# A change to a kernel

A Trainium2 kernel in raw Bass. Each change is traced through the code before it is run; then its result is given, and at the end why.

## The inputs

From the reference program:

~~~python
kernel_name = 'mk_gnn_preln_d2_gnn_r32_c5fe02'
~~~

The reference program's inputs, by name, type and shape:

~~~text
x: float32 [3125, 128]
src: int32 [50000]
dst: int32 [50000]
L0_gnn_W: float32 [128, 128]
L0_gnn_b: float32 [128]
L1_gnn_W_in: float32 [128, 128]
L1_gnn_b_in: float32 [128]
L1_gnn_W1: float32 [128, 256]
L1_gnn_b1: float32 [256]
L1_gnn_W2: float32 [256, 128]
L1_gnn_b2: float32 [128]
L1_gnn_clearance: float32 [1]
~~~

## The kernel

This version passes the check below. Parts that the changes do not touch are left out, as marked.

~~~python
from contextlib import ExitStack
import concourse.bass as bass
from concourse import mybir
ALU = mybir.AluOpType
ACT = mybir.ActivationFunctionType
AX = mybir.AxisListType
F32 = mybir.dt.float32
F16 = mybir.dt.float16
I32 = mybir.dt.int32
P = 128
STEPS = 12
DT = 6.0 / STEPS
EPS = 1e-5
LN_SCALE = 2.0 ** 11
J = 7
CH = 512
GROUPS = 26
STEPS_1 = 8
STEPS_2 = GROUPS // 2
CLASSES = 32
TILES = (4, 3, 4, 3, 4, 3, 4)
ds = bass.ds
def wait(eng, sem, value):
    if not (isinstance(value, int) and value <= 0):
        eng.wait_ge(sem, value)
class Chain:
    def __init__(self, eng, sem, base=0):
        self.eng, self.sem, self.base, self.n = eng, sem, base, 0
# ... lines 29 to 32 left out
def graph_layers_kernel(nc, x, src, dst, W0, b0, W_in, b_in, W1, b1, W2, b2, clearance, out):
    N, D = x.shape
    E = src.shape[0]
    HID = W1.shape[1]
    KT = sum(TILES)
    EC = 2 * STEPS_1 * GROUPS
    WJ = 448
    NP = J * WJ
    WC = NP // CLASSES
    NCH = len(TILES)
    PW = KT * 2 * D
    K0 = [sum(TILES[:c]) for c in range(NCH)]
    assert E <= P * EC and D == P and WC <= P and CLASSES * WC == NP and N <= NP and HID == 2 * D and NP <= KT * P and KT * P - NP < P
    rdeg_dram = nc.dram_tensor("rdeg_scratch", [NP], F32, kind="Internal").ap()
    w_max_dram = nc.dram_tensor("w_max_scratch", [P * 3], F32, kind="Internal").ap()
    x_dram = nc.dram_tensor("x_scratch", [P, KT * D], F32, kind="Internal").ap()
    x1_dram = nc.dram_tensor("x1_scratch", [P, KT * D], F32, kind="Internal").ap()
    def pieces(c):
        for tile in range(K0[c], K0[c] + TILES[c]):
            for j in range(CLASSES):
                first = WC * j
                stop = first + -(-(N - j) // CLASSES)
                lo, hi = max(first, tile * P), min(stop, (tile + 1) * P)
                if lo < hi:
                    yield j + CLASSES * (lo - first), hi - lo, lo - tile * P, tile
    PIECES = [list(pieces(c)) for c in range(NCH)]
    def piece_rows(dram, piece):
        row, n, _, _ = piece
        return dram[ds(row, n, CLASSES), :]
    def piece_tile(tiles, piece):
        _, n, p, tile = piece
        return tiles[p:p + n, tile, :]
    with ExitStack() as ctx:
        def sb(name, shape, dt=F32):
            return ctx.enter_context(nc.sbuf_tensor(name, shape, dt))
        def sem(name):
            return ctx.enter_context(nc.semaphore(name))
        adj = sb("adj", [P, KT * NP], F16)
        parts = sb("parts", [P, 2 * PW], F16)
        state = sb("state", [P, KT * P])
        rdeg = sb("rdeg", [P, NP])
        agg = sb("agg", [P, CH])
        work = sb("work", [P, 6 * CH])
# ... lines 76 to 79 left out
        ident = sb("ident", [P, P])
        ident_f16 = sb("ident_f16", [P, P], F16)
        b1_col = sb("b1_col", [P, 2])
        decay = sb("decay", [P, 2])
        bound = sb("bound", [P, STEPS + 1])
        scale = sb("scale", [P, STEPS + 1])
        unscale = sb("unscale", [P, STEPS + 1])
# ... lines 87 to 91 left out
        stat = sb("stat", [P, 8, 4])
        overflow = sb("overflow", [P, 1], I32)
        psum = ctx.enter_context(nc.psum_tensor("psum", [P, 8, CH], F32))
# ... lines 95 to 103 left out
        def pairs(v, n):
            return v.rearrange("p (u n t) -> p u n t", n=n, t=2)
# ... lines 106 to 178 left out
            sem("s_hi0"), sem("s_lo0"), sem("s_cn"))
        s_wm, s_wmout, s_wmall = sem("s_wm"), sem("s_wmout"), sem("s_wmall")
        s_soh, s_moh, s_mused, s_bankfree = sem("s_soh"), sem("s_moh"), sem("s_mused"), sem("s_bankfree")
        N_XLOADS = sum(len(p) for p in PIECES)
        N_WLOADS = 9
        N_EDGES = 4
        PAD_SRC = -CLASSES * P * (KT + 1)
# ... lines 186 to 193 left out
        FLAGB = 4
        DEG = ps[J][:, 0:WJ]
        BANK_CLASSES = (5, 5, 5, 5, 4, 4, 4)
# ... lines 197 to 201 left out
        with nc.Block() as block:
            @block.sync
            def _(sp):
                sp.wait_ge(s_fill, 2)
                for dram, tile in ((src, src_i), (dst, dst_i)):
                    for part, rows_of_part in edge_rows(dram, tile):
                        sp.dma_start(rows_of_part, part).then_inc(s_edges, 16)
                sp.dma_start(w0_f32, W0).then_inc(s_w, 16)
                sp.dma_start(w_in, W_in).then_inc(s_w, 16)
                sp.dma_start(w1_f32, W1).then_inc(s_w, 16)
                sp.dma_start(w2_f32, W2.rearrange("(h p) n -> p h n", p=P)).then_inc(s_w, 16)
                for row, dram in ((b0_row, b0), (b2_row, b2), (b_in_row, b_in)):
                    sp.dma_start(row, dram.rearrange("(a n) -> a n", a=1).broadcast_to([P, D])).then_inc(s_w, 16)
                with nc.allow_non_contiguous_dma("bias columns"):
                    sp.dma_start(b1_col[:, :], b1.rearrange("(h p) -> p h", p=P)).then_inc(s_w, 16)
                    sp.dma_start(decay[:, 0:1], clearance.rearrange("(a n) -> a n", a=1).broadcast_to([P, 1])).then_inc(s_w, 16)
                sp.wait_ge(s_fill, 3)
                for c in range(0, NCH, 2):
                    for piece in PIECES[c]:
                        sp.dma_start(piece_tile(x_all, piece), piece_rows(x, piece)).then_inc(s_xall, 16)
                sp.wait_ge(s_xall, 16 * N_XLOADS)
                sp.dma_start(x_dram[:, :], parts[:, 0:PW].bitcast(F32)).then_inc(s_xkept, 16)
                sp.wait_ge(s_wm, 7)
                with nc.allow_non_contiguous_dma("three words a partition"):
                    sp.dma_start(w_max_dram.rearrange("(p c) -> p c", c=3), w_max[:, 6:9]).then_inc(s_wmout, 16)
                sp.wait_ge(s_wmout, 16)
                sp.dma_start(w_max_all, w_max_dram.rearrange("(a n) -> a n", a=1).broadcast_to([P, 3 * P]))\
                    .then_inc(s_wmall, 16)
            @block.gpsimd
            def _(pool):
                pool.memset(src_i, PAD_SRC).then_inc(s_fill, 1)
                pool.memset(dst_i, 0).then_inc(s_fill, 1)
                pool.memset(parts[:, 0:PW].bitcast(F32), 0.0).then_inc(s_fill, 1)
                pool.memset(one_column, 0.0).then_inc(s_fill, 1)
                pool.iota(pairs(iota2, P)[:, 0, :, :], [[1, P], [0, 2]], base=0, channel_multiplier=0,
                          allow_small_or_imprecise_dtypes=True).then_inc(s_iota, 1)
                pool.memset(ident[:, :], 0.0).then_inc(s_id, 1)
                pool.memset(tri, 1.0).then_inc(s_id, 1)
                pool.wait_ge(s_id, 2)
                pool.affine_select(out=ident[:, :], in_=ident[:, :], compare_op=ALU.not_equal, fill=1.0, base=0,
                                   pattern=[[-1, P]], channel_multiplier=1).then_inc(s_const, 1)
                pool.affine_select(out=tri, in_=tri, compare_op=ALU.is_ge, fill=0.0, base=-1,
                                   pattern=[[1, P]], channel_multiplier=-1).then_inc(s_tri, 1)
                pool.wait_ge(s_fill, 4)
                pool.memset(one_column[:, P:P + 1], 1.0).then_inc(s_zero, 1)
                pool.memset(zeros, 0.0).then_inc(s_zero, 1)
                pool.memset(all_ones, 1.0).then_inc(s_zero, 1)
# ... lines 249 to 315 left out
            def _(dve):
# ... lines 317 to 320 left out
                RE = 1.5 * 2.0 ** 23
# ... lines 322 to 358 left out
                def row_one_hots(i, rank, u, ring, s_row, s_used, uses):
                    wait(dve, s_used, (i - len(ring) + 1) * uses)
                    nc.vector.tensor_tensor(pairs(ring[i % len(ring)], P), over_places(rank[:, i * u:(i + 1) * u], P),
                                            iota_over(u // 2, P), ALU.is_equal).then_inc(s_row, 1)
# ... lines 363 to 374 left out
                for g, (_, lo, hi) in enumerate(RANK1):
                    dve.wait_ge(p_rankc, g + 1)
                    for i in range(lo, hi):
                        row_one_hots(i, rank1, U1, row_oh1, p_row, p_used, USES1)
                nc.vector.tensor_reduce(rank_max[:, 0:1], rank1, AX.X, ALU.max).then_inc(s_flag, 1)
                link(nc.vector.tensor_scalar(decay[:, 1:2], decay[:, 0:1], 0.0, -1.0, ALU.max, ALU.mult))
                link(nc.vector.tensor_scalar(stat[:, 0, 0:1], decay[:, 1:2], DT, 1.0, ALU.mult, ALU.add))
                link(nc.vector.tensor_scalar(stat[:, 0, 1:2], stat[:, 0, 0:1], -1.0, None, ALU.mult))
                link(nc.vector.tensor_tensor(stat[:, 0, 0:1], stat[:, 0, 0:1], stat[:, 0, 1:2], ALU.max))
                link(nc.vector.memset(bound[:, 0:1], 1.0))
                for t in range(STEPS):
                    link(nc.vector.tensor_scalar(bound[:, t + 1:t + 2], bound[:, t:t + 1], stat[:, 0, 0:1], DT,
# ... lines 387 to 572 left out
            def _(sp):
                with overflowed(sp):
                    sp.wait_ge(g_fill, 2)
                    for dram, tile in ((src, src_g), (dst, dst_g)):
                        for part, rows_of_part in edge_rows(dram, tile):
                            sp.dma_start(rows_of_part, part).then_inc(g_edges, 16)
            @block.gpsimd
            def _(pool):
                with overflowed(pool):
                    pool.memset(src_g, PAD_SRC).then_inc(g_fill, 1)
                    pool.memset(dst_g, 0).then_inc(g_fill, 1)
                    pool.memset(one_column_g, 0.0).then_inc(g_ones, 1)
                    pool.wait_ge(g_ones, 1)
                    pool.memset(one_column_g[:, P:P + 1], 1.0).then_inc(g_ones, 1)
                    pool.iota(iota_dst, [[1, NP]], base=-(NP // 2), channel_multiplier=0,
                              allow_small_or_imprecise_dtypes=True).then_inc(g_iota, 1)
                    pool.iota(iota_g, [[1, P]], base=0, channel_multiplier=0,
                              allow_small_or_imprecise_dtypes=True).then_inc(g_iota, 1)
            @block.vector
            def _(dve):
                with overflowed(dve):
                    link = Chain(dve, g_edge_f)
                    dve.wait_ge(g_edges, 64)
                    dve.wait_ge(g_iota, 2)
                    for whole, pos in ((src_g, src_f), (dst_g, dst_f)):
                        link(nc.vector.tensor_scalar(class_g, whole, CLASSES - 1, None, ALU.bitwise_and))
                        link(nc.vector.scalar_tensor_tensor(pos, class_g, float(CLASSES * WC - 1), whole,
                                                            ALU.mult, ALU.add))
                        link(nc.vector.tensor_scalar(pos, pos, 1.0 / CLASSES, None, ALU.mult))
                    link(nc.vector.tensor_scalar(dst_f, dst_f, float(-(NP // 2)), None, ALU.add))
                    dve.sem_inc(s_evac, 1)
                    with dve.Fori(0, KT) as k:
                        with dve.Fori(0, EC) as c:
                            n = k * EC + c
                            dve.wait_ge(s_ohused, n + 1)
                            nc.vector.tensor_scalar(onehot_dst[:, ds((n % 2) * NP, NP)], iota_dst,
                                                    dst_f[:, ds(c, 1)], None, ALU.is_equal)
                            nc.vector.tensor_scalar(onehot_src[:, ds((n % 2) * P, P)], iota_g, src_f[:, ds(c, 1)],
                                                    None, ALU.is_equal).then_inc(s_oh, 1)
                        dve.wait_ge(s_oh, (k + 1) * EC)
                        nc.vector.tensor_scalar(src_f, src_f, float(-P), None, ALU.add).then_inc(s_rel, 1)
                        dve.wait_ge(s_rel, k + 1)
                        dve.wait_ge(s_ohused, 2 + (k + 1) * EC)
                        for i in range(J):
                            last = nc.vector.tensor_copy(adj[:, ds(k * NP + WJ * i, WJ)], ps[i][:, 0:WJ])
                        last.then_inc(s_evac, 1)
            @block.tensor
            def _(pe):
                with overflowed(pe):
                    pe.sem_inc(s_ohused, 2)
                    def products(k, c, start, stop):
                        n = k * EC + c
                        pe.wait_ge(s_oh, n + 1)
                        for i in range(J):
                            last = nc.tensor.matmul(ps[i][:, 0:WJ], onehot_src[:, ds((n % 2) * P, P)],
                                                    onehot_dst[:, ds((n % 2) * NP + WJ * i, WJ)], start=start, stop=stop)
                        last.then_inc(s_ohused, 1)
                        return last
                    with pe.Fori(0, KT) as k:
                        pe.wait_ge(s_evac, k + 1)
                        products(k, 0, True, False)
                        with pe.Fori(1, EC - 1) as c:
                            products(k, c, False, False)
                        products(k, EC - 1, False, True)
                    pe.wait_ge(s_evac, KT + 1)
                    pe.wait_ge(g_ones, 2)
                    nc.tensor.matmul(DEG, one_column_g[:, 0:P], adj[:, 0:WJ], start=True, stop=False)
                    with pe.Fori(0, KT) as k:
                        for j in range(J):
                            nc.tensor.matmul(DEG, one_column_g[:, P - j:2 * P - j], adj[:, ds(k * NP + j * WJ, WJ)],
                                             start=False, stop=False)
                    nc.tensor.matmul(DEG, one_column_g[:, 0:P], adj[:, 0:WJ], start=False, stop=True)
        LAST = STEPS - 1
# ... lines 646 to 649 left out
        diff = work[:, 5 * CH:6 * CH]
        x_buf, normed, squares, pre_buf, x1_buf, lnt_buf = hid[0], hid[1], work[:, 3 * CH:4 * CH], work[:, 4 * CH:5 * CH], diff, work[:, 0:CH]
        x1_all = parts[:, 0:PW].bitcast(F32)
        rdeg_rows = rdeg[0:J, 0:WJ]
        def cols(c):
            return slice(K0[c] * P, min((K0[c] + TILES[c]) * P, NP))
        def width(c):
            return min(TILES[c] * P, NP - K0[c] * P)
        def nodes(c):
            return TILES[c] * D
        def tiles_of(region, c):
            return region[:, K0[c] * D:(K0[c] + TILES[c]) * D]
        def half_tiles(t, c, h):
            v = parts[:, (t % 2) * PW + K0[c] * 2 * D:(t % 2) * PW + (K0[c] + TILES[c]) * 2 * D]
            return v.rearrange("p (a h d) -> p a h d", a=TILES[c], h=2)[:, :, h, :]
        def by_tile(v, c):
            return v.rearrange("p (a d) -> p a d", a=TILES[c])
        def row_over(row, c):
            return row.rearrange("p (o d) -> p o d", o=1).broadcast_to([P, TILES[c], D])
        HALVES = ((0, 0), (1, 0), (0, 1))
        s_degmax, s_rdeg, s_rdegout, s_rdegall = sem("s_degmax"), sem("s_rdeg"), sem("s_rdegout"), sem("s_rdegall")
        u_agg, u_sum, u_y, u_xin, u_add, u_x1, u_x1out, u_mean = (
            sem("u_agg"), sem("u_sum"), sem("u_y"), sem("u_xin"), sem("u_add"), sem("u_x1"), sem("u_x1out"), sem("u_mean"))
        u_sq, u_var, u_root, u_cf, u_inv, u_ln, u_lnt, u_lntc, u_in, u_pre, u_st, u_hi, u_lo = (
            sem("u_sq"), sem("u_var"), sem("u_root"), sem("u_cf"), sem("u_inv"), sem("u_ln"), sem("u_lnt"),
            sem("u_lntc"), sem("u_in"), sem("u_pre"), sem("u_st"), sem("u_hi"), sem("u_lo"))
        (t_agg, t_aggs, t_ahi, t_alo, t_hid, t_gelu, t_hhi, t_hlo, t_out, t_pre, t_tanh, t_cs, t_state, t_shi,
         t_parts, t_x1, t_fin, t_store) = (
            sem("t_agg"), sem("t_aggs"), sem("t_ahi"), sem("t_alo"), sem("t_hid"), sem("t_gelu"), sem("t_hhi"),
            sem("t_hlo"), sem("t_out"), sem("t_pre"), sem("t_tanh"), sem("t_cs"), sem("t_state"), sem("t_shi"),
            sem("t_parts"), sem("t_x1"), sem("t_fin"), sem("t_store"))
        Y, LNT, INB = ps[6], ps[7], ps[5]
        HIDB, OUTB = (ps[2], ps[3]), ps[4]
        def bank_of(n):
            return ps[n % 2]
        with nc.Block() as block:
            @block.sync
            def _(sp):
                for c in range(NCH):
                    wait(sp, u_add, c)
                    sp.dma_start(x_buf[:, 0:nodes(c)], tiles_of(x_dram, c)).then_inc(u_xin, 16)
                    if c == 0:
                        sp.wait_ge(s_rdeg, 1)
                        sp.dma_start(rdeg_dram.rearrange("(j m) -> j m", j=J), rdeg_rows).then_inc(s_rdegout, 16)
                        sp.wait_ge(s_rdegout, 16)
                        sp.dma_start(rdeg[:, :], rdeg_dram.rearrange("(a n) -> a n", a=1).broadcast_to([P, NP]))\
                            .then_inc(s_rdegall, 16)
                    sp.wait_ge(u_x1, c + 1)
                    sp.dma_start(tiles_of(x1_dram, c), x1_buf[:, 0:nodes(c)]).then_inc(u_x1out, 16)
                sp.wait_ge(u_x1out, 16 * NCH)
                sp.wait_ge(t_agg, LAST * NCH)
                sp.dma_start(x1_all, x1_dram[:, :]).then_inc(t_x1, 16)
                n = 0
                for c in range(NCH):
                    sp.wait_ge(t_fin, c + 1)
                    for piece in PIECES[c]:
                        sp.dma_start(piece_rows(out, piece), piece_tile(x1_all.rearrange("p (k d) -> p k d", k=KT), piece))\
                            .then_inc(t_store, 16)
                        n += 1
                sp.wait_ge(t_store, 16 * n)
            @block.tensor
            def _(pe):
                def aggregate(n, t, c, before=None, after=None, tiles=range(KT)):
                    for k in tiles:
                        if before is not None:
                            before(k)
                        for h in range(2):
                            at = (t % 2) * PW + (2 * k + h) * D
                            last = nc.tensor.matmul(bank_of(n)[:, 0:width(c)], parts[:, at:at + D],
                                                    adj[:, k * NP + cols(c).start:k * NP + cols(c).stop],
                                                    start=(k == 0 and h == 0), stop=(k == KT - 1 and h == 1))
                        if after is not None:
                            after(k)
                    return last
                def product(c):
                    pe.wait_ge(u_sum, c + 1)
                    wait(pe, u_x1, c)
                    for i in range(TILES[c]):
                        last = nc.tensor.matmul(Y[:, i * D:(i + 1) * D], agg[:, i * P:(i + 1) * P], w0t,
                                                start=True, stop=True)
                    last.then_inc(u_y, 1)
                def normed_to_features(c):
                    pe.wait_ge(u_ln, c + 1)
                    wait(pe, u_lntc, c)
                    for i in range(TILES[c]):
                        last = nc.tensor.transpose(LNT[:, i * P:(i + 1) * P], normed[:, i * D:(i + 1) * D], ident[:, :])
                    last.then_inc(u_lnt, 1)
                def input_product(c):
                    pe.wait_ge(u_lntc, c + 1)
                    wait(pe, u_pre, c)
                    for i in range(TILES[c]):
                        last = nc.tensor.matmul(INB[:, i * D:(i + 1) * D], lnt_buf[:, i * P:(i + 1) * P], w_in,
                                                start=True, stop=True)
                    last.then_inc(u_in, 1)
                for c in range(NCH):
                    def after(k, c=c):
                        if c >= 1 and k == 2:
                            product(c - 1)
                        if c >= 2 and k == 4:
                            normed_to_features(c - 2)
                        if c >= 2 and k == 10:
                            input_product(c - 2)
                    wait(pe, u_sum, c - 1)
                    aggregate(c, 1, c, after=after).then_inc(u_agg, 1)
                def project_up(n, c):
                    pe.wait_ge(t_alo, n + 1)
                    wait(pe, t_gelu, 2 * n)
                    for half in range(2):
                        for i, (hw, ha) in enumerate(HALVES):
                            last = nc.tensor.matmul(HIDB[half][:, 0:width(c)], w1_half[hw][:, half * P:(half + 1) * P],
                                                    agg_half[ha][:, 0:width(c)], start=(i == 0), stop=(i == 2))
                        last.then_inc(t_hid, 1)
                def project_down(n, c):
                    wait(pe, t_pre, n)
                    pe.wait_ge(t_hlo, 2 * n + 2)
                    for a in range(TILES[c]):
                        for half in range(2):
                            for i, (hw, ha) in enumerate(HALVES):
                                last = nc.tensor.matmul(OUTB[:, a * D:(a + 1) * D], hid_half[half][ha][:, a * P:(a + 1) * P],
                                                        w2_half[hw][:, half, :], start=(half == 0 and i == 0),
                                                        stop=(half == 1 and i == 2))
                    last.then_inc(t_out, 1)
                EARLY, LATE = range(K0[NCH - 1]), range(K0[NCH - 1], KT)
                def state_halves(t, c):
                    if t == 0:
                        pe.wait_ge(u_lo, c + 1)
                    else:
                        pe.wait_ge(t_parts, (t - 1) * NCH + c + 1)
                HOOKS = {2: ((4, project_up, 0), (10, project_up, 1), (14, project_down, 0), (23, project_down, 1)),
                         3: ((8, project_up, 2), (20, project_down, 2)),
                         4: ((5, project_up, 3), (19, project_down, 3)),
                         5: ((5, project_up, 4), (19, project_down, 4)),
                         6: ((5, project_up, 5), (16, project_down, 5))}
                for t in range(STEPS):
                    n0 = t * NCH
                    def first(k, t=t):
                        if k in K0:
                            state_halves(t, K0.index(k))
# ... lines 788 to 813 left out
                    state_halves(t, NCH - 1)
                    for c in range(2):
                        aggregate(NCH + n0 + c, t, c, tiles=LATE).then_inc(t_agg, 1)
                    for c in range(2, NCH):
                        n = n0 + c
                        def after(k, n0=n0, c=c):
                            for tile, part_of, chunk in HOOKS[c]:
                                if k == tile:
                                    part_of(n0 + chunk, chunk)
                        pe.wait_ge(t_aggs, n - 1)
                        aggregate(NCH + n, t, c, None, after).then_inc(t_agg, 1)
                project_up(STEPS * NCH - 1, NCH - 1)
                project_down(STEPS * NCH - 1, NCH - 1)
            @block.scalar
            def _(act):
                def features(c):
                    act.wait_ge(u_lnt, c + 1)
                    wait(act, u_in, c)
                    nc.scalar.activation(lnt_buf[:, 0:nodes(c)], LNT[:, 0:nodes(c)], ACT.Copy).then_inc(u_lntc, 1)
                def variance(c):
                    act.wait_ge(u_mean, c + 1)
                    for i in range(TILES[c]):
                        ins = nc.scalar.activation(squares[:, i * D:(i + 1) * D], x1_buf[:, i * D:(i + 1) * D], ACT.Square,
                                                   bias=stat[:, 1, i:i + 1], accum_out=stat[:, 2, i:i + 1])
                    ins.then_inc(u_sq, 1)
                    act.wait_ge(u_sq, c + 1)
                    nc.scalar.activation(stat[:, 3, 0:TILES[c]], stat[:, 2, 0:TILES[c]], ACT.Copy, scale=1.0 / D,
                                         bias=EPS).then_inc(u_var, 1)
                    act.wait_ge(u_var, c + 1)
                    nc.scalar.activation(stat[:, 4, 0:TILES[c]], stat[:, 3, 0:TILES[c]], ACT.Sqrt).then_inc(u_root, 1)
                def normalize(c):
                    act.wait_ge(u_inv, c + 1)
                    wait(act, u_lnt, c)
                    for i in range(TILES[c]):
                        ins = nc.scalar.activation(normed[:, i * D:(i + 1) * D], x1_buf[:, i * D:(i + 1) * D], ACT.Relu,
                                                   scale=stat[:, 5, i:i + 1], bias=stat[:, 6, i:i + 1])
                    ins.then_inc(u_ln, 1)
                def first_state(c):
                    act.wait_ge(u_pre, c + 1)
                    nc.scalar.activation(tiles_of(state, c), pre_buf[:, 0:nodes(c)], ACT.Tanh).then_inc(u_st, 1)
                for c in range(NCH):
                    if c >= 1:
                        features(c - 1)
                    variance(c)
                    if c >= 1:
                        first_state(c - 1)
                    normalize(c)
                features(NCH - 1)
                first_state(NCH - 1)
                def gelu(t, c):
                    n = t * NCH + c
                    for half in range(2):
                        act.wait_ge(t_hid, 2 * n + 1 + half)
                        wait(act, t_hlo, 2 * n - 1 + half)
                        nc.scalar.activation(hid[half][:, 0:width(c)], HIDB[half][:, 0:width(c)], ACT.Gelu,
                                             bias=b1_col[:, half:half + 1], scale=gelu_scale[:, t:t + 1]).then_inc(t_gelu, 1)
                def tanh(t, c):
                    act.wait_ge(t_pre, t * NCH + c + 1)
                    nc.scalar.activation(diff[:, 0:nodes(c)], diff[:, 0:nodes(c)], ACT.Tanh).then_inc(t_tanh, 1)
                for t in range(STEPS):
                    gelu(t, 0)
                    gelu(t, 1)
                    tanh(t, 0)
                    for c in range(2, NCH - 1):
                        tanh(t, c - 1)
                        gelu(t, c)
                    tanh(t, NCH - 2)
                    gelu(t, NCH - 1)
                    tanh(t, NCH - 1)
            @block.vector
            def _(dve):
                def residual(c):
# ... lines 886 to 896 left out
                    nc.vector.tensor_tensor(by_tile(x1_buf[:, 0:n], c), by_tile(x1_buf[:, 0:n], c), row_over(b0_row, c),
                                            ALU.add).then_inc(u_x1, 1)
                    dve.wait_ge(u_x1, c + 1)
                    link(nc.vector.tensor_reduce(stat[:, 0, 0:TILES[c]], by_tile(x1_buf[:, 0:n], c), AX.X, ALU.add))
                    nc.vector.tensor_scalar(stat[:, 1, 0:TILES[c]], stat[:, 0, 0:TILES[c]], -1.0 / D, None, ALU.mult)\
                        .then_inc(u_mean, 1)
                def add_bias(c):
                    dve.wait_ge(u_in, c + 1)
                    wait(dve, u_st, c)
                    nc.vector.tensor_tensor(by_tile(pre_buf[:, 0:nodes(c)], c), by_tile(INB[:, 0:nodes(c)], c),
                                            row_over(b_in_row, c), ALU.add).then_inc(u_pre, 1)
                def inverse_root(c):
                    neg_mean, var, root, inv, shift, tmp = (stat[:, i, 0:TILES[c]] for i in (1, 3, 4, 5, 6, 7))
                    dve.wait_ge(u_root, c + 1)
                    link(nc.vector.reciprocal(inv, root))
                    link(nc.vector.tensor_tensor(tmp, var, inv, ALU.mult))
                    link(nc.vector.tensor_tensor(tmp, root, tmp, ALU.add))
                    link(nc.vector.tensor_scalar(tmp, tmp, 0.5, None, ALU.mult))
                    link(nc.vector.reciprocal(inv, tmp))
                    nc.vector.tensor_tensor(shift, neg_mean, inv, ALU.mult).then_inc(u_inv, 1)
# ... lines 917 to 934 left out
                add_bias(NCH - 1)
                first_halves(NCH - 1)
                def mean(t, c):
                    n = t * NCH + c
                    w = width(c)
                    dve.wait_ge(t_agg, n + 1)
                    wait(dve, t_alo, n)
                    nc.vector.tensor_tensor(agg[:, 0:w], bank_of(NCH + n)[:, 0:w], rdeg[:, cols(c)], ALU.mult)\
                        .then_inc(t_aggs, 1)
                    dve.wait_ge(t_aggs, n + 1)
                    wait(dve, t_hid, 2 * n)
                    nc.vector.tensor_copy(agg_half[0][:, 0:w], agg[:, 0:w]).then_inc(t_ahi, 1)
                    dve.wait_ge(t_ahi, n + 1)
                    nc.vector.tensor_tensor(agg_half[1][:, 0:w], agg[:, 0:w], agg_half[0][:, 0:w], ALU.subtract)\
                        .then_inc(t_alo, 1)
                def split_hidden(t, c):
                    n = t * NCH + c
                    w = width(c)
                    wait(dve, t_out, n)
                    for half in range(2):
                        hi, lo = hid_half[half]
                        dve.wait_ge(t_gelu, 2 * n + 1 + half)
                        nc.vector.tensor_scalar(hi[:, 0:w], hid[half][:, 0:w], mlp_scale[:, 1:2], None, ALU.mult)\
                            .then_inc(t_hhi, 1)
                        dve.wait_ge(t_hhi, 2 * n + 1 + half)
                        nc.vector.scalar_tensor_tensor(lo[:, 0:w], hid[half][:, 0:w], mlp_scale[:, 1:2], hi[:, 0:w],
                                                       ALU.mult, ALU.subtract).then_inc(t_hlo, 1)
                def before_tanh(t, c):
                    dve.wait_ge(t_out, t * NCH + c + 1)
                    nc.vector.scalar_tensor_tensor(by_tile(diff[:, 0:nodes(c)], c), by_tile(OUTB[:, 0:nodes(c)], c),
                                                   out_unscale[:, :], row_over(b2_row, c), ALU.mult, ALU.add).then_inc(t_pre, 1)
                def update(t, c):
                    n = t * NCH + c
                    s, d = tiles_of(state, c), diff[:, 0:nodes(c)]
                    dve.wait_ge(t_tanh, n + 1)
                    nc.vector.scalar_tensor_tensor(d, s, decay[:, 1:2], d, ALU.mult, ALU.add).then_inc(t_cs, 1)
                    dve.wait_ge(t_cs, n + 1)
                    nc.vector.scalar_tensor_tensor(s, d, DT, s, ALU.mult, ALU.add).then_inc(t_state, 1)
                    dve.wait_ge(t_state, n + 1)
                    if t == LAST:
                        dve.wait_ge(t_x1, 16)
                        nc.vector.tensor_tensor(tiles_of(x1_all, c), tiles_of(x1_all, c), s, ALU.add).then_inc(t_fin, 1)
                        return
                    hi, lo = half_tiles(t + 1, c, 0), half_tiles(t + 1, c, 1)
                    nc.vector.tensor_scalar(hi, by_tile(s, c), scale[:, t + 1:t + 2], None, ALU.mult).then_inc(t_shi, 1)
                    dve.wait_ge(t_shi, n + 1)
                    nc.vector.scalar_tensor_tensor(lo, by_tile(s, c), scale[:, t + 1:t + 2], hi, ALU.mult, ALU.subtract)\
                        .then_inc(t_parts, 1)
                dve.wait_ge(s_rdegall, 16)
                dve.wait_ge(u_x1out, 16 * NCH)
                for t in range(STEPS):
                    mean(t, 0)
                    mean(t, 1)
                    split_hidden(t, 0)
# ... lines 989 to 999 left out
                    split_hidden(t, NCH - 1)
                    before_tanh(t, NCH - 1)
                    update(t, NCH - 1)
_INS = ['x', 'src', 'dst', 'L0_gnn_W', 'L0_gnn_b', 'L1_gnn_W_in', 'L1_gnn_b_in', 'L1_gnn_W1', 'L1_gnn_b1', 'L1_gnn_W2',
        'L1_gnn_b2', 'L1_gnn_clearance']
def kernel(**inputs):
    import numpy as _np
# ... lines 1007 to 1011 left out
    for name in _INS:
        a = _np.ascontiguousarray(inputs[name])
        arrays[f"in_{name}"] = a
        args.append(nc.dram_tensor(f"in_{name}", a.shape, _mybir.dt.from_np(a.dtype), kind="ExternalInput").ap())
    shape = inputs['x'].shape
    args.append(nc.dram_tensor("out_0", shape, _mybir.dt.float32, kind="ExternalOutput").ap())
# ... lines 1018 to 1021 left out
~~~

## The check

Each version is built for the chip and then run in the instruction-level simulator with its race detector on. The run must end, and the outputs must be finite and agree with the reference within bounds. A version can fail by a data race, a semaphore race, a deadlock, NaN or inf, wrong values, a read of memory that it has not written, or a refusal by the build. The simulator fills memory that was never written with NaN and refuses most reads of bytes that still belong to an earlier tile.

## Change 1, to the kernel above

~~~diff
--- before.py
+++ after.py
@@ -19,6 +19,7 @@
 STEPS_2 = GROUPS // 2
 CLASSES = 32
 TILES = (4, 3, 4, 3, 4, 3, 4)
+ENDS = (2, 2)
 ds = bass.ds
 def wait(eng, sem, value):
     if not (isinstance(value, int) and value <= 0):
@@ -41,21 +42,22 @@
     WC = NP // CLASSES
     NCH = len(TILES)
     PW = KT * 2 * D
-    K0 = [sum(TILES[:c]) for c in range(NCH)]
+    SIZES = TILES + ENDS
+    K0 = [sum(TILES[:c]) for c in range(NCH)] + [KT - sum(ENDS), KT - ENDS[1]]
     assert E <= P * EC and D == P and WC <= P and CLASSES * WC == NP and N <= NP and HID == 2 * D and NP <= KT * P and KT * P - NP < P
     rdeg_dram = nc.dram_tensor("rdeg_scratch", [NP], F32, kind="Internal").ap()
     w_max_dram = nc.dram_tensor("w_max_scratch", [P * 3], F32, kind="Internal").ap()
     x_dram = nc.dram_tensor("x_scratch", [P, KT * D], F32, kind="Internal").ap()
     x1_dram = nc.dram_tensor("x1_scratch", [P, KT * D], F32, kind="Internal").ap()
     def pieces(c):
-        for tile in range(K0[c], K0[c] + TILES[c]):
+        for tile in range(K0[c], K0[c] + SIZES[c]):
             for j in range(CLASSES):
                 first = WC * j
                 stop = first + -(-(N - j) // CLASSES)
                 lo, hi = max(first, tile * P), min(stop, (tile + 1) * P)
                 if lo < hi:
                     yield j + CLASSES * (lo - first), hi - lo, lo - tile * P, tile
-    PIECES = [list(pieces(c)) for c in range(NCH)]
+    PIECES = [list(pieces(c)) for c in range(NCH + len(ENDS))]
     def piece_rows(dram, piece):
         row, n, _, _ = piece
         return dram[ds(row, n, CLASSES), :]
@@ -80,7 +82,7 @@
         ident = sb("ident", [P, P])
         ident_f16 = sb("ident_f16", [P, P], F16)
         b1_col = sb("b1_col", [P, 2])
-        decay = sb("decay", [P, 2])
+        decay = sb("decay", [P, 3])
         bound = sb("bound", [P, STEPS + 1])
         scale = sb("scale", [P, STEPS + 1])
         unscale = sb("unscale", [P, STEPS + 1])
@@ -179,7 +181,7 @@
             sem("s_hi0"), sem("s_lo0"), sem("s_cn"))
         s_wm, s_wmout, s_wmall = sem("s_wm"), sem("s_wmout"), sem("s_wmall")
         s_soh, s_moh, s_mused, s_bankfree = sem("s_soh"), sem("s_moh"), sem("s_mused"), sem("s_bankfree")
-        N_XLOADS = sum(len(p) for p in PIECES)
+        N_XLOADS = sum(len(p) for p in PIECES[:NCH])
         N_WLOADS = 9
         N_EDGES = 4
         PAD_SRC = -CLASSES * P * (KT + 1)
@@ -378,9 +380,9 @@
                         row_one_hots(i, rank1, U1, row_oh1, p_row, p_used, USES1)
                 nc.vector.tensor_reduce(rank_max[:, 0:1], rank1, AX.X, ALU.max).then_inc(s_flag, 1)
                 link(nc.vector.tensor_scalar(decay[:, 1:2], decay[:, 0:1], 0.0, -1.0, ALU.max, ALU.mult))
-                link(nc.vector.tensor_scalar(stat[:, 0, 0:1], decay[:, 1:2], DT, 1.0, ALU.mult, ALU.add))
-                link(nc.vector.tensor_scalar(stat[:, 0, 1:2], stat[:, 0, 0:1], -1.0, None, ALU.mult))
-                link(nc.vector.tensor_tensor(stat[:, 0, 0:1], stat[:, 0, 0:1], stat[:, 0, 1:2], ALU.max))
+                link(nc.vector.tensor_scalar(decay[:, 2:3], decay[:, 1:2], DT, 1.0, ALU.mult, ALU.add))
+                link(nc.vector.tensor_scalar(stat[:, 0, 1:2], decay[:, 2:3], -1.0, None, ALU.mult))
+                link(nc.vector.tensor_tensor(stat[:, 0, 0:1], decay[:, 2:3], stat[:, 0, 1:2], ALU.max))
                 link(nc.vector.memset(bound[:, 0:1], 1.0))
                 for t in range(STEPS):
                     link(nc.vector.tensor_scalar(bound[:, t + 1:t + 2], bound[:, t:t + 1], stat[:, 0, 0:1], DT,
@@ -652,21 +654,26 @@
         x1_all = parts[:, 0:PW].bitcast(F32)
         rdeg_rows = rdeg[0:J, 0:WJ]
         def cols(c):
-            return slice(K0[c] * P, min((K0[c] + TILES[c]) * P, NP))
+            return slice(K0[c] * P, min((K0[c] + SIZES[c]) * P, NP))
         def width(c):
-            return min(TILES[c] * P, NP - K0[c] * P)
+            return min(SIZES[c] * P, NP - K0[c] * P)
         def nodes(c):
-            return TILES[c] * D
+            return SIZES[c] * D
         def tiles_of(region, c):
-            return region[:, K0[c] * D:(K0[c] + TILES[c]) * D]
+            return region[:, K0[c] * D:(K0[c] + SIZES[c]) * D]
         def half_tiles(t, c, h):
-            v = parts[:, (t % 2) * PW + K0[c] * 2 * D:(t % 2) * PW + (K0[c] + TILES[c]) * 2 * D]
-            return v.rearrange("p (a h d) -> p a h d", a=TILES[c], h=2)[:, :, h, :]
+            v = parts[:, (t % 2) * PW + K0[c] * 2 * D:(t % 2) * PW + (K0[c] + SIZES[c]) * 2 * D]
+            return v.rearrange("p (a h d) -> p a h d", a=SIZES[c], h=2)[:, :, h, :]
         def by_tile(v, c):
-            return v.rearrange("p (a d) -> p a d", a=TILES[c])
+            return v.rearrange("p (a d) -> p a d", a=SIZES[c])
         def row_over(row, c):
-            return row.rearrange("p (o d) -> p o d", o=1).broadcast_to([P, TILES[c], D])
+            return row.rearrange("p (o d) -> p o d", o=1).broadcast_to([P, SIZES[c], D])
         HALVES = ((0, 0), (1, 0), (0, 1))
+        def chunks_of(t):
+            return list(range(NCH)) if t < LAST else list(range(NCH - 1)) + [NCH, NCH + 1]
+        def turn(t, c):
+            return t * NCH + (c if c < NCH else c - 1)
+        LAST_STORES = (PIECES[NCH + 1][0::2], PIECES[NCH + 1][1::2])
         s_degmax, s_rdeg, s_rdegout, s_rdegall = sem("s_degmax"), sem("s_rdeg"), sem("s_rdegout"), sem("s_rdegall")
         u_agg, u_sum, u_y, u_xin, u_add, u_x1, u_x1out, u_mean = (
             sem("u_agg"), sem("u_sum"), sem("u_y"), sem("u_xin"), sem("u_add"), sem("u_x1"), sem("u_x1out"), sem("u_mean"))
@@ -674,10 +681,10 @@
             sem("u_sq"), sem("u_var"), sem("u_root"), sem("u_cf"), sem("u_inv"), sem("u_ln"), sem("u_lnt"),
             sem("u_lntc"), sem("u_in"), sem("u_pre"), sem("u_st"), sem("u_hi"), sem("u_lo"))
         (t_agg, t_aggs, t_ahi, t_alo, t_hid, t_gelu, t_hhi, t_hlo, t_out, t_pre, t_tanh, t_cs, t_state, t_shi,
-         t_parts, t_x1, t_fin, t_store) = (
+         t_parts, t_x1, t_base, t_fin, t_store) = (
             sem("t_agg"), sem("t_aggs"), sem("t_ahi"), sem("t_alo"), sem("t_hid"), sem("t_gelu"), sem("t_hhi"),
             sem("t_hlo"), sem("t_out"), sem("t_pre"), sem("t_tanh"), sem("t_cs"), sem("t_state"), sem("t_shi"),
-            sem("t_parts"), sem("t_x1"), sem("t_fin"), sem("t_store"))
+            sem("t_parts"), sem("t_x1"), sem("t_base"), sem("t_fin"), sem("t_store"))
         Y, LNT, INB = ps[6], ps[7], ps[5]
         HIDB, OUTB = (ps[2], ps[3]), ps[4]
         def bank_of(n):
@@ -699,14 +706,12 @@
                 sp.wait_ge(u_x1out, 16 * NCH)
                 sp.wait_ge(t_agg, LAST * NCH)
                 sp.dma_start(x1_all, x1_dram[:, :]).then_inc(t_x1, 16)
-                n = 0
-                for c in range(NCH):
-                    sp.wait_ge(t_fin, c + 1)
-                    for piece in PIECES[c]:
+                for i, c in enumerate(chunks_of(LAST)):
+                    sp.wait_ge(t_fin, i + 1)
+                    for piece in PIECES[c] if c <= NCH else LAST_STORES[0]:
                         sp.dma_start(piece_rows(out, piece), piece_tile(x1_all.rearrange("p (k d) -> p k d", k=KT), piece))\
                             .then_inc(t_store, 16)
-                        n += 1
-                sp.wait_ge(t_store, 16 * n)
+                sp.wait_ge(t_store, 16 * sum(len(PIECES[c]) for c in chunks_of(LAST)))
             @block.tensor
             def _(pe):
                 def aggregate(n, t, c, before=None, after=None, tiles=range(KT)):
@@ -724,20 +729,20 @@
                 def product(c):
                     pe.wait_ge(u_sum, c + 1)
                     wait(pe, u_x1, c)
-                    for i in range(TILES[c]):
+                    for i in range(SIZES[c]):
                         last = nc.tensor.matmul(Y[:, i * D:(i + 1) * D], agg[:, i * P:(i + 1) * P], w0t,
                                                 start=True, stop=True)
                     last.then_inc(u_y, 1)
                 def normed_to_features(c):
                     pe.wait_ge(u_ln, c + 1)
                     wait(pe, u_lntc, c)
-                    for i in range(TILES[c]):
+                    for i in range(SIZES[c]):
                         last = nc.tensor.transpose(LNT[:, i * P:(i + 1) * P], normed[:, i * D:(i + 1) * D], ident[:, :])
                     last.then_inc(u_lnt, 1)
                 def input_product(c):
                     pe.wait_ge(u_lntc, c + 1)
                     wait(pe, u_pre, c)
-                    for i in range(TILES[c]):
+                    for i in range(SIZES[c]):
                         last = nc.tensor.matmul(INB[:, i * D:(i + 1) * D], lnt_buf[:, i * P:(i + 1) * P], w_in,
                                                 start=True, stop=True)
                     last.then_inc(u_in, 1)
@@ -762,7 +767,7 @@
                 def project_down(n, c):
                     wait(pe, t_pre, n)
                     pe.wait_ge(t_hlo, 2 * n + 2)
-                    for a in range(TILES[c]):
+                    for a in range(SIZES[c]):
                         for half in range(2):
                             for i, (hw, ha) in enumerate(HALVES):
                                 last = nc.tensor.matmul(OUTB[:, a * D:(a + 1) * D], hid_half[half][ha][:, a * P:(a + 1) * P],
@@ -779,7 +784,9 @@
                          3: ((8, project_up, 2), (20, project_down, 2)),
                          4: ((5, project_up, 3), (19, project_down, 3)),
                          5: ((5, project_up, 4), (19, project_down, 4)),
-                         6: ((5, project_up, 5), (16, project_down, 5))}
+                         6: ((5, project_up, 5), (16, project_down, 5)),
+                         NCH: ((9, project_up, 5), (24, project_down, 5)),
+                         NCH + 1: ((5, project_up, NCH), (20, project_down, NCH))}
                 for t in range(STEPS):
                     n0 = t * NCH
                     def first(k, t=t):
@@ -814,16 +821,16 @@
                     state_halves(t, NCH - 1)
                     for c in range(2):
                         aggregate(NCH + n0 + c, t, c, tiles=LATE).then_inc(t_agg, 1)
-                    for c in range(2, NCH):
-                        n = n0 + c
-                        def after(k, n0=n0, c=c):
+                    for c in chunks_of(t)[2:]:
+                        n = turn(t, c)
+                        def after(k, t=t, c=c):
                             for tile, part_of, chunk in HOOKS[c]:
                                 if k == tile:
-                                    part_of(n0 + chunk, chunk)
+                                    part_of(turn(t, chunk), chunk)
                         pe.wait_ge(t_aggs, n - 1)
                         aggregate(NCH + n, t, c, None, after).then_inc(t_agg, 1)
-                project_up(STEPS * NCH - 1, NCH - 1)
-                project_down(STEPS * NCH - 1, NCH - 1)
+                project_up(turn(LAST, NCH + 1), NCH + 1)
+                project_down(turn(LAST, NCH + 1), NCH + 1)
             @block.scalar
             def _(act):
                 def features(c):
@@ -832,19 +839,19 @@
                     nc.scalar.activation(lnt_buf[:, 0:nodes(c)], LNT[:, 0:nodes(c)], ACT.Copy).then_inc(u_lntc, 1)
                 def variance(c):
                     act.wait_ge(u_mean, c + 1)
-                    for i in range(TILES[c]):
+                    for i in range(SIZES[c]):
                         ins = nc.scalar.activation(squares[:, i * D:(i + 1) * D], x1_buf[:, i * D:(i + 1) * D], ACT.Square,
                                                    bias=stat[:, 1, i:i + 1], accum_out=stat[:, 2, i:i + 1])
                     ins.then_inc(u_sq, 1)
                     act.wait_ge(u_sq, c + 1)
-                    nc.scalar.activation(stat[:, 3, 0:TILES[c]], stat[:, 2, 0:TILES[c]], ACT.Copy, scale=1.0 / D,
+                    nc.scalar.activation(stat[:, 3, 0:SIZES[c]], stat[:, 2, 0:SIZES[c]], ACT.Copy, scale=1.0 / D,
                                          bias=EPS).then_inc(u_var, 1)
                     act.wait_ge(u_var, c + 1)
-                    nc.scalar.activation(stat[:, 4, 0:TILES[c]], stat[:, 3, 0:TILES[c]], ACT.Sqrt).then_inc(u_root, 1)
+                    nc.scalar.activation(stat[:, 4, 0:SIZES[c]], stat[:, 3, 0:SIZES[c]], ACT.Sqrt).then_inc(u_root, 1)
                 def normalize(c):
                     act.wait_ge(u_inv, c + 1)
                     wait(act, u_lnt, c)
-                    for i in range(TILES[c]):
+                    for i in range(SIZES[c]):
                         ins = nc.scalar.activation(normed[:, i * D:(i + 1) * D], x1_buf[:, i * D:(i + 1) * D], ACT.Relu,
                                                    scale=stat[:, 5, i:i + 1], bias=stat[:, 6, i:i + 1])
                     ins.then_inc(u_ln, 1)
@@ -861,14 +868,14 @@
                 features(NCH - 1)
                 first_state(NCH - 1)
                 def gelu(t, c):
-                    n = t * NCH + c
+                    n = turn(t, c)
                     for half in range(2):
                         act.wait_ge(t_hid, 2 * n + 1 + half)
                         wait(act, t_hlo, 2 * n - 1 + half)
                         nc.scalar.activation(hid[half][:, 0:width(c)], HIDB[half][:, 0:width(c)], ACT.Gelu,
                                              bias=b1_col[:, half:half + 1], scale=gelu_scale[:, t:t + 1]).then_inc(t_gelu, 1)
                 def tanh(t, c):
-                    act.wait_ge(t_pre, t * NCH + c + 1)
+                    act.wait_ge(t_pre, turn(t, c) + 1)
                     nc.scalar.activation(diff[:, 0:nodes(c)], diff[:, 0:nodes(c)], ACT.Tanh).then_inc(t_tanh, 1)
                 for t in range(STEPS):
                     gelu(t, 0)
@@ -877,9 +884,14 @@
                     for c in range(2, NCH - 1):
                         tanh(t, c - 1)
                         gelu(t, c)
-                    tanh(t, NCH - 2)
-                    gelu(t, NCH - 1)
-                    tanh(t, NCH - 1)
+                    for before, c in zip(chunks_of(t)[NCH - 2:], chunks_of(t)[NCH - 1:]):
+                        tanh(t, before)
+                        gelu(t, c)
+                    tanh(t, chunks_of(t)[-1])
+                act.wait_ge(t_fin, NCH + 1)
+                for piece in LAST_STORES[1]:
+                    act.dma_start(piece_rows(out, piece), piece_tile(x1_all.rearrange("p (k d) -> p k d", k=KT), piece))\
+                        .then_inc(t_store, 16)
             @block.vector
             def _(dve):
                 def residual(c):
@@ -897,8 +909,8 @@
                     nc.vector.tensor_tensor(by_tile(x1_buf[:, 0:n], c), by_tile(x1_buf[:, 0:n], c), row_over(b0_row, c),
                                             ALU.add).then_inc(u_x1, 1)
                     dve.wait_ge(u_x1, c + 1)
-                    link(nc.vector.tensor_reduce(stat[:, 0, 0:TILES[c]], by_tile(x1_buf[:, 0:n], c), AX.X, ALU.add))
-                    nc.vector.tensor_scalar(stat[:, 1, 0:TILES[c]], stat[:, 0, 0:TILES[c]], -1.0 / D, None, ALU.mult)\
+                    link(nc.vector.tensor_reduce(stat[:, 0, 0:SIZES[c]], by_tile(x1_buf[:, 0:n], c), AX.X, ALU.add))
+                    nc.vector.tensor_scalar(stat[:, 1, 0:SIZES[c]], stat[:, 0, 0:SIZES[c]], -1.0 / D, None, ALU.mult)\
                         .then_inc(u_mean, 1)
                 def add_bias(c):
                     dve.wait_ge(u_in, c + 1)
@@ -906,7 +918,7 @@
                     nc.vector.tensor_tensor(by_tile(pre_buf[:, 0:nodes(c)], c), by_tile(INB[:, 0:nodes(c)], c),
                                             row_over(b_in_row, c), ALU.add).then_inc(u_pre, 1)
                 def inverse_root(c):
-                    neg_mean, var, root, inv, shift, tmp = (stat[:, i, 0:TILES[c]] for i in (1, 3, 4, 5, 6, 7))
+                    neg_mean, var, root, inv, shift, tmp = (stat[:, i, 0:SIZES[c]] for i in (1, 3, 4, 5, 6, 7))
                     dve.wait_ge(u_root, c + 1)
                     link(nc.vector.reciprocal(inv, root))
                     link(nc.vector.tensor_tensor(tmp, var, inv, ALU.mult))
@@ -935,7 +947,7 @@
                 add_bias(NCH - 1)
                 first_halves(NCH - 1)
                 def mean(t, c):
-                    n = t * NCH + c
+                    n = turn(t, c)
                     w = width(c)
                     dve.wait_ge(t_agg, n + 1)
                     wait(dve, t_alo, n)
@@ -948,7 +960,7 @@
                     nc.vector.tensor_tensor(agg_half[1][:, 0:w], agg[:, 0:w], agg_half[0][:, 0:w], ALU.subtract)\
                         .then_inc(t_alo, 1)
                 def split_hidden(t, c):
-                    n = t * NCH + c
+                    n = turn(t, c)
                     w = width(c)
                     wait(dve, t_out, n)
                     for half in range(2):
@@ -960,9 +972,22 @@
                         nc.vector.scalar_tensor_tensor(lo[:, 0:w], hid[half][:, 0:w], mlp_scale[:, 1:2], hi[:, 0:w],
                                                        ALU.mult, ALU.subtract).then_inc(t_hlo, 1)
                 def before_tanh(t, c):
-                    dve.wait_ge(t_out, t * NCH + c + 1)
+                    dve.wait_ge(t_out, turn(t, c) + 1)
+                    if t == LAST:
+                        wait(dve, t_fin, turn(t, c) - LAST * NCH)
                     nc.vector.scalar_tensor_tensor(by_tile(diff[:, 0:nodes(c)], c), by_tile(OUTB[:, 0:nodes(c)], c),
                                                    out_unscale[:, :], row_over(b2_row, c), ALU.mult, ALU.add).then_inc(t_pre, 1)
+                def last_base(c):
+                    v = tiles_of(x1_all, c)
+                    dve.wait_ge(t_x1, 16)
+                    nc.vector.scalar_tensor_tensor(v, tiles_of(state, c), decay[:, 2:3], v, ALU.mult, ALU.add)\
+                        .then_inc(t_base, 1)
+                def last_update(c):
+                    n = turn(LAST, c)
+                    v = tiles_of(x1_all, c)
+                    dve.wait_ge(t_tanh, n + 1)
+                    dve.wait_ge(t_base, n - LAST * NCH + 1)
+                    nc.vector.scalar_tensor_tensor(v, diff[:, 0:nodes(c)], DT, v, ALU.mult, ALU.add).then_inc(t_fin, 1)
                 def update(t, c):
                     n = t * NCH + c
                     s, d = tiles_of(state, c), diff[:, 0:nodes(c)]
@@ -971,10 +996,6 @@
                     dve.wait_ge(t_cs, n + 1)
                     nc.vector.scalar_tensor_tensor(s, d, DT, s, ALU.mult, ALU.add).then_inc(t_state, 1)
                     dve.wait_ge(t_state, n + 1)
-                    if t == LAST:
-                        dve.wait_ge(t_x1, 16)
-                        nc.vector.tensor_tensor(tiles_of(x1_all, c), tiles_of(x1_all, c), s, ALU.add).then_inc(t_fin, 1)
-                        return
                     hi, lo = half_tiles(t + 1, c, 0), half_tiles(t + 1, c, 1)
                     nc.vector.tensor_scalar(hi, by_tile(s, c), scale[:, t + 1:t + 2], None, ALU.mult).then_inc(t_shi, 1)
                     dve.wait_ge(t_shi, n + 1)
@@ -982,7 +1003,7 @@
                         .then_inc(t_parts, 1)
                 dve.wait_ge(s_rdegall, 16)
                 dve.wait_ge(u_x1out, 16 * NCH)
-                for t in range(STEPS):
+                for t in range(LAST):
                     mean(t, 0)
                     mean(t, 1)
                     split_hidden(t, 0)
@@ -1000,6 +1021,27 @@
                     split_hidden(t, NCH - 1)
                     before_tanh(t, NCH - 1)
                     update(t, NCH - 1)
+                t, last = LAST, chunks_of(LAST)
+                mean(t, 0)
+                mean(t, 1)
+                split_hidden(t, 0)
+                split_hidden(t, 1)
+                last_base(0)
+                before_tanh(t, 0)
+                last_base(1)
+                last_update(0)
+                for before, c in zip(last[1:], last[2:]):
+                    if c <= NCH:
+                        mean(t, c)
+                        before_tanh(t, before)
+                    else:
+                        before_tanh(t, before)
+                        mean(t, c)
+                    last_update(before)
+                    split_hidden(t, c)
+                    last_base(c)
+                before_tanh(t, last[-1])
+                last_update(last[-1])
 _INS = ['x', 'src', 'dst', 'L0_gnn_W', 'L0_gnn_b', 'L1_gnn_W_in', 'L1_gnn_b_in', 'L1_gnn_W1', 'L1_gnn_b1', 'L1_gnn_W2',
         'L1_gnn_b2', 'L1_gnn_clearance']
 def kernel(**inputs):
~~~

### Trace

1. Hunks in order.
 - `ENDS = (2, 2)`, `SIZES`, `K0`, `pieces`, `PIECES`: chunk tables grow from 7 to 9 entries.
 - `decay` goes from [P, 2] to [P, 3].
 - `N_XLOADS` is limited to `PIECES[:NCH]`.
 - Decay set-up: 1 + DT·decay is kept in `decay[:, 2:3]`.
 - `cols`, `width`, `nodes`, `tiles_of`, `half_tiles`, `by_tile`, `row_over` use `SIZES`. `chunks_of`, `turn`, `LAST_STORES` and semaphore `t_base` are new.
 - SP stores run over `chunks_of(LAST)`; the odd pieces of the last chunk go to ACT.
 - PE: `HOOKS` entries 7 and 8, loop over `chunks_of(t)[2:]`, closing projections of chunk 8.
 - ACT: `turn` in `gelu` and `tanh`, new tail order, new stores.
 - DVE: `before_tanh` waits `t_fin` in the last step; `last_base` and `last_update` are new; the tail of `update` is removed; the loop is `range(LAST)` with a separate last step.

2. Shapes. KT = 25, NP = 3136, NCH = 7. `K0` = 0, 4, 7, 11, 14, 18, 21, then 25−4 = 21 and 25−2 = 23. Chunk 7 is tiles 21–22 with `width` 256. Chunk 8 is tiles 23–24, `width` = min(256, 3136−2944) = 192, `cols` 2944:3136. Together they cover old chunk 6 exactly: 448 columns and four node tiles. Pieces are cut per tile, so splitting the chunk leaves the rows and their number unchanged.

3. Does the longer `K0` mislead `first`? `if k in K0` is now also true at k = 23, where `K0.index(23)` is 8; at t = 0 that would wait `u_lo` ≥ 9. k = 21 still gives index 6. `EARLY` is `range(K0[NCH - 1])` = 0..20, and `state_halves(t, NCH - 1)` is called explicitly before the `LATE` tiles. The line that passes `first` is left out. The printed split puts the hook on the early tiles, and later aggregates pass `None` as `before`. On what is printed, 23 is never offered to it.

4. Turn numbers at t = 11: chunks 0–5 are 77–82, chunk 7 is 77+6 = 83, chunk 8 is 84. For t < 11, `turn` is the old formula and the ACT zip gives tanh 5, gelu 6, tanh 6, as before.

5. PE against DVE, first trips of step 11. Aggregate 79 (chunk 2) runs up(77) at k = 4 (`t_alo` ≥ 78, from mean 0), up(78) at k = 10, down(77) at k = 14 (`t_hlo` ≥ 156) and down(78) at k = 23 (`t_pre` ≥ 78). DVE runs mean 0, mean 1, split 0, split 1, base 0, before_tanh 0. Split 1 needs `t_out` ≥ 78, supplied at k = 14; before_tanh 0 then supplies `t_pre` = 78 before DVE waits for aggregate 79 in mean 2. No cycle.

6. Middle trip, pair (4, 5). Mean 5 needs `t_agg` ≥ 83 and `t_hid` ≥ 164; up(81) is at k = 5 of aggregate 82. before_tanh 4 needs `t_out` ≥ 82, from k = 19 of that aggregate. Then tanh 4, gelu 5 on ACT. gelu 5 needs up(82), now at k = 9 of aggregate 83, which needs `t_alo` ≥ 83 from mean 5. Split 5 follows and gives `t_hlo` = 166.

7. Last trips. down(82) at k = 24 of aggregate 83 needs `t_pre` ≥ 82 and `t_hlo` ≥ 166, both from pair (4, 5), so aggregate 83 ends. Mean 7 reads it; before_tanh 5 has `t_out` = 83; last_update 5 gets tanh 5. Aggregate 84 runs up(83) at k = 5 (`t_alo` ≥ 84), ACT runs gelu 7, split 7 raises `t_hlo` to 168, and down(83) at k = 20 also has `t_pre` ≥ 83. Pair (7, 8) then does before_tanh 7 (`t_out` ≥ 84), mean 8 (`t_agg` ≥ 85), last_update 7. up(84) needs `t_alo` ≥ 85 and 168 gelus; gelu 8 follows tanh 7; split 8 reaches 170; down(84) gives `t_out` = 85. The chain drains to the end.

8. PSUM banks. Aggregate n uses bank (7+n) % 2 behind `pe.wait_ge(t_aggs, n - 1)`: turn 84 waits 83, meaning mean 82, the previous reader of that bank, is done. `OUTB` is rewritten only after `t_pre` ≥ n. `start=True` of slice a clears bits in the whole bank, but each slice's group is closed before the next opens, which the Trainium skill's PSUM page allows: bits, not data, are cleared.

9. Does chunk 8 read unwritten columns? `project_down` with a = 1 reads columns 128:256 of `hid_half`, and split 8 writes only 0:192. Columns 192:256 hold chunk 7's halves from split 7, finite and ordered by `t_hlo`. They reach only output rows 64–127 of tile 24, above node 3135, and `pieces` stores none of those.

10. `diff` reuse. The old `update` waited for `t_state` before the next writer; that is gone in the last step. before_tanh instead waits `t_fin` ≥ `turn` − 77: chunk 1 waits 1, chunk 7 waits 6, chunk 8 waits 7. last_update of the preceding chunk is always issued earlier on DVE, so the wait can be met and covers its read of `diff`. Chunk 0 skips the wait; the last reader of `diff` there was update(10, 6), which waited `t_state` itself.

11. `x1_all` accesses. The load waits `t_agg` ≥ 77, so step 10's reads of the even half of `parts` are over; step 11 reads the odd half. `last_base` waits `t_x1` ≥ 16, reads `state` (settled by update's `t_state` wait) and writes v in place with identical access patterns. `last_update` waits `t_base` ≥ 1, 2, …, 8 in the order issued. Two SBUF inputs start at partition 0 and the scalar is fp32 [P, 1]: legal on the Vector engine.

12. Arithmetic. Old result: x1 + s + DT·(decay·s + tanh). New: x1 + (1 + DT·decay)·s, then + DT·tanh. Equal up to rounding. `decay[:, 2:3]` is written through `link` and read by the next two linked instructions; set-up leaves `stat[:, 0, 0:1]` as max(q, −q), as before. The body of `Chain.__call__` is left out.

13. Stores. SP's i-th chunk waits `t_fin` ≥ i+1, up to 8; ACT waits `t_fin` ≥ 8, which is the total. SP takes even pieces and ACT odd pieces of chunk 8: disjoint rows. Both increment `t_store`, and the single wait is for the full sum, so no partial count can satisfy it, consistent with the Trainium skill's DMA page on shared semaphores. ACT is an allowed HWDGE issuer.

14. Removed increments: `t_cs`, `t_state` and `t_shi` stop at 77, and their printed waits sit only in `update`, now run for t < 11. `t_parts` for step 11 needs at most 77, reached by update(10, 6). `decay` grows by 4 bytes a partition; the full total cannot be formed because declarations are left out.

15. Weighing. Nothing printed fails. The riskiest new access is `before_tanh` overwriting `diff`, closed by `wait(dve, t_fin, turn(t, c) - LAST * NCH)`; next is the in-place `x1_all` sum, closed by the `t_base` wait. The residual doubt is `first` in unseen lines. The forecast is a pass.

Verdict before the run: it passes the check (chance of passing: 90 in 100).

### Result

The version passed the check. It also gave the right result on a Trainium2 chip.

## Why change 1 passed

A near version failed with a data race:

~~~text
RaceCondition: Single-core race (core 0)
WRITE(work) without proper synchronization with prior op READ(work) which is DVE instruction #1300, but this WRITE is only synchronized with DVE instructions through #1299.
Prior Instruction I-15097 : DVE TensorScalarPtr wait:S[t_base]>=7 out=[dt.float32@parts_set+2688:[[6400, 128], [1, 256]]] in=[dt.float32@work_set+2560:[[3072, 128], [1, 256]], 0.5, dt.float32@parts_set+2688:[[6400, 128], [1, 256]]] op0=AluOpType.mult reverse0=False op1=AluOpType.add reverse1=False apply_transpose=False is_tensor_scalar_addr=False is_scalar_tensor_tensor=True is_tensor_tensor_scan=False negate_second_output=False  update:S[t_fin]++1
[cut]
~~~

From that version to this one:

~~~diff
--- before.py
+++ after.py
@@ -974,4 +974,6 @@
                 def before_tanh(t, c):
                     dve.wait_ge(t_out, turn(t, c) + 1)
+                    if t == LAST:
+                        wait(dve, t_fin, turn(t, c) - LAST * NCH)
                     nc.vector.scalar_tensor_tensor(by_tile(diff[:, 0:nodes(c)], c), by_tile(OUTB[:, 0:nodes(c)], c),
                                                    out_unscale[:, :], row_over(b2_row, c), ALU.mult, ALU.add).then_inc(t_pre, 1)
@@ -1030,12 +1032,12 @@
                 last_update(0)
                 for before, c in zip(last[1:], last[2:]):
-                    mean(t, c)
-                    before_tanh(t, before)
-                    if c < NCH:
-                        last_update(before)
-                        split_hidden(t, c)
+                    if c <= NCH:
+                        mean(t, c)
+                        before_tanh(t, before)
                     else:
-                        split_hidden(t, c)
-                        last_update(before)
+                        before_tanh(t, before)
+                        mean(t, c)
+                    last_update(before)
+                    split_hidden(t, c)
                     last_base(c)
                 before_tanh(t, last[-1])
~~~

In the last step every chunk reuses `diff`: `last_update` reads it, then the next `before_tanh` overwrites it. The last step no longer calls `update`, whose `t_state` wait separated the two. Now `wait(dve, t_fin, turn(t, c) - LAST * NCH)` does: chunk 8 has turn 84, so it waits `t_fin` ≥ 7, which chunk 7's `last_update` raises, the seventh increment.

The near version lacked that wait. Its message names a read with `wait:S[t_base]>=7`, width 256 and `update:S[t_fin]++1`: chunk 7's `last_update`. The unordered write is not printed; likely it is `before_tanh` for chunk 8. There the pairs (5, 7) and (7, 8) ran `split_hidden(t, c)` before `last_update(before)`, because `c < NCH` is false for 7 and 8. The `t_out` that `before_tanh` for chunk 8 awaits therefore proved DVE work only through the split, matching "#1299", one short of #1300.

In the pairs up to (4, 5) `split_hidden` came after `last_update`, so its own `t_hhi` waits, and the `t_out` that depends on it, covered the read. After pair (5, 7) `mean(t, c)` of the last pair still stood between `last_update` and the next `before_tanh`, and its own `t_aggs` wait covered the read; after the last pair no `mean` follows. This version restores the order of the earlier pairs, `last_update(before)` ahead of `split_hidden(t, c)`, for the last two and adds the explicit wait.

The deciding rule, from the message, is that an overwrite on the same engine needs a completed wait or an explicit drain covering the earlier read; DVE issue order did not satisfy the checker. The near version was not run on the chip.

The trace in hindsight. The forecast was right. Step 10 decided it: it found that the `t_state` separation was gone and closed the reuse of `diff` with the `t_fin` wait, values 1, 6 and 7, which recount correctly against `turn`. The turns 77 to 84, the `t_hlo` values 156 to 170 and the 8 `t_fin` increments also recount. Step 14 counts `t_shi` among the removed increments, but the old `update` returned before `t_shi` at `t == LAST`, so it stopped at 77 already.

Step 3 rested on left-out lines, inferring that `first` never meets k = 23; step 12 left `Chain.__call__` unseen; step 14 could not form the space total. The pass settles all three for the checker. Step 10 did not mention that the reordered `split_hidden` also covers the last pair.

To carry over. When a change removes a wait between a buffer's last read and its next overwrite on the Vector engine, check each pair, the last one especially, for a wait whose increment comes from that read or from a later compute instruction on that engine, or for an explicit drain.
